# A change to a kernel

A Trainium2 kernel in raw Bass. Each change is traced through the code before it is run; then its result is given, and at the end why.

## The inputs

The reference program's inputs, by name, type and shape:

~~~text
x: float32 [32, 64, 1024]
cond_128: float32 [32, 128]
L0_cond_W0: float32 [128, 128]
L0_cond_b0: float32 [128]
L0_cond_W1: float32 [128, 128]
L0_cond_b1: float32 [128]
L0_cond_W2: float32 [128, 8]
L0_cond_b2: float32 [8]
L0_cond_weight: float32 [8, 64, 64, 1]
L0_cond_bias_k: float32 [8, 64]
L0_ffn_W_base: float32 [1024, 1024]
L0_ffn_gate_W: float32 [8, 1024]
L0_ffn_A: float32 [8, 8, 1024]
L0_ffn_B: float32 [8, 1024, 8]
~~~

## The kernel

This version passes the check below. Parts that the changes do not touch are left out, as marked.

~~~python
import concourse.bass as bass
from concourse import mybir
from contextlib import ExitStack
F32 = mybir.dt.float32
F32R = mybir.dt.float32r
U32 = mybir.dt.uint32
I32 = mybir.dt.int32
ACT = mybir.ActivationFunctionType
ALU = mybir.AluOpType
AX = mybir.AxisListType
P = 128
BATCH, CH, D = 32, 64, 1024
TOK = BATCH * CH
TILES = TOK // P
PAIRS = TILES // 2
KC = D // P
K = 8
E, R = 8, 8
ER = E * R
SCALING = 2.0
HID = 128
GZ = E + ER
OG = P // K // 2
NG = CH // OG
REP = P // K
AGG_BANK = 2
GS = 160
NAT = 4
G = 3
WIDTH = [364, 366, 366]
FIRST = [0, 364, 730]
NCOL = GZ + D
assert sum(WIDTH) == NCOL
SKIP = [GZ, 0, 0]
OUT0 = [0, WIDTH[0] - GZ, WIDTH[0] - GZ + WIDTH[1]]
OUTN = [WIDTH[0] - GZ, WIDTH[1], WIDTH[2]]
C_EMB, C_W0, C_W1, C_W2 = 0, 32, 160, 288
C_B0, C_B1, C_B2 = 296, 297, 298
C_MLP = 306
C_BK = 306
C_WL = C_BK + P
C_ALL = C_WL + NG * P
PC = 2
PIECES = G * KC // PC
PER_G = KC // PC
def build(nc, x, xt, wext, wn, bt, small, out):
    x_t = x.rearrange("b c h -> (b c) h").rearrange("(t p) h -> t p h", p=P)
    out_t = out.rearrange("b c h -> (b c) h").rearrange("(t p) h -> t p h", p=P)
    with ExitStack() as ctx:
        def sb(name, shape, dt=F32):
            return ctx.enter_context(nc.sbuf_tensor(name, shape, dt))
        def ps(name):
            return ctx.enter_context(nc.psum_tensor(name, [P, 512], F32))
        def sem(name):
            return ctx.enter_context(nc.semaphore(name))
# ... lines 56 to 62 left out
        w_sum = sb("w_sum", [P, NCOL])
        b_hi = sb("b_hi", [P, D], F32R)
        b_lo = sb("b_lo", [P, D], F32R)
        xt_raw = sb("xt_raw", [P, 2, D])
        xt_hi = sb("xt_hi", [P, 2, D], F32R)
        xt_lo = sb("xt_lo", [P, 2, D], F32R)
        x_nat = sb("x_nat", [P, 2, D])
# ... lines 70 to 75 left out
        bias = sb("bias", [P, TILES])
# ... lines 77 to 90 left out
        ident = sb("ident", [P, P])
# ... lines 92 to 101 left out
        weight = sb("weight", [P, 2])
        gate_a = sb("gate_a", [P, E])
        gate = sb("gate", [P, E])
        lora = sb("lora", [P, ER])
        lora_split = sb("lora_split", [P, 2, ER], F32R)
        lora_t = sb("lora_t", [P, P], F32R)
        z_ps = [ps(f"z_ps{g}") for g in range(G)]
        o_ps = [ps(f"o_ps{g}") for g in range(G)]
        t_ps = ps("t_ps")
        s_ps = ps("s_ps")
        mlp_loaded = sem("mlp_loaded")
        par_loaded = sem("par_loaded")
        bt_loaded = sem("bt_loaded")
# ... lines 115 to 117 left out
        xn_loaded = [sem("xn_loaded_even"), sem("xn_loaded_odd")]
        w_loaded = [sem(f"w_loaded{n}") for n in range(PIECES)]
        out_stored = [sem("out_stored_even"), sem("out_stored_odd")]
        consts = sem("consts")
# ... lines 122 to 124 left out
        expert_ready = sem("expert_ready")
# ... lines 126 to 137 left out
        w_hi_ready = sem("w_hi_ready")
        w_lo_ready = sem("w_lo_ready")
        g_part_ready = sem("g_part_ready")
        g_sum_mm = sem("g_sum_mm")
        g_sum_ready = sem("g_sum_ready")
        late_biased = sem("late_biased")
        wn_loaded = [sem(f"wn_loaded{n}") for n in range(NAT)]
        r_step = sem("r_step")
        diag_step = sem("diag_step")
        sum_mm = sem("sum_mm")
        sum_ready = sem("sum_ready")
        b_hi_ready = sem("b_hi_ready")
        b_lo_ready = sem("b_lo_ready")
        x_hi_ready = sem("x_hi_ready")
        x_lo_ready = sem("x_lo_ready")
        x0_hi_ready = sem("x0_hi_ready")
        x1_hi_ready = sem("x1_hi_ready")
        x01_lo_ready = sem("x01_lo_ready")
        x_biased = sem("x_biased")
        z_done = sem("z_done")
        z_hi_ready = sem("z_hi_ready")
        z_lo_ready = sem("z_lo_ready")
        blk_hi_ready = sem("blk_hi_ready")
        blk_lo_ready = sem("blk_lo_ready")
        o_done = sem("o_done")
        gate_step = sem("gate_step")
        ratio_ready = sem("ratio_ready")
        lora_t_mm = sem("lora_t_mm")
        lora_t_ready = sem("lora_t_ready")
        main_done = sem("main_done")
        evacuated = sem("evacuated")
        GATE_STEPS = 13
        Z_FIRST = [(0, 0), (1, 0), (0, 1), (0, 2), (1, 1), (1, 2)]
        agg_banks = [o_ps[1], o_ps[2], t_ps, z_ps[2]]
        def w_cols(w, g, k):
            at = KC * FIRST[g] + k * WIDTH[g]
            return w[:, at:at + WIDTH[g]]
        def piece(w, n):
            g, q = n // PER_G, n % PER_G
            at = KC * FIRST[g] + q * PC * WIDTH[g]
            return w[:, at:at + PC * WIDTH[g]]
        def x_half(half):
            return slice(half * D // 2, (half + 1) * D // 2)
        def z_at(t, g):
            return o_ps[0] if isinstance(t, int) and (t, g) == (0, 0) else z_ps[g]
        def z_place(t, g):
            if isinstance(t, int) and (t, g) in Z_FIRST:
                return Z_FIRST.index((t, g)) + 1
            return G * t + g + 1
        def z_cols(z, g):
            return z[:, FIRST[g]:FIRST[g] + WIDTH[g]]
        block = ctx.enter_context(nc.Block())
        @block.sync
        def _(sp):
            def load_xt(t, parity):
                sp.dma_start(xt_raw[:, parity, :], xt[t]).then_inc(xt_loaded[parity], 16)
            def load_xn(t, parity):
                sp.dma_start(x_nat[:, parity, :], x_t[t]).then_inc(xn_loaded[parity], 16)
            sp.dma_start(par[:, 0:C_MLP], small[:, 0:C_MLP]).then_inc(mlp_loaded, 16)
            def load_x01(t, half):
                cols = x_half(half)
                sp.dma_start(xt_raw[:, t, cols], xt[t][:, cols]).then_inc((x0_loaded, x1_loaded)[t][half], 16)
            def load_w(n):
                sp.dma_start(piece(w_raw, n), piece(wext, n)).then_inc(w_loaded[n], 16)
# ... lines 202 to 208 left out
            load_w(3)
            sp.dma_start(par[:, C_MLP:C_ALL], small[:, C_MLP:C_ALL]).then_inc(par_loaded, 16)
            for n in range(PER_G, PIECES):
                load_w(n)
            for half in range(2):
                sp.dma_start(out_sb[half * ER:(half + 1) * ER, 0, :], bt).then_inc(bt_loaded, 16)
            sp.wait_ge(x01_lo_ready, 3)
            load_xt(2, 0)
            load_xn(0, 0)
            load_xn(1, 1)
            def load_wn(n):
                sp.dma_start(w_nat[:, n % NAT, :], wn[n * P:(n + 1) * P, :]).then_inc(wn_loaded[n % NAT], 16)
            for n in range(NAT):
                load_wn(n)
            sp.wait_ge(x01_lo_ready, 4)
            load_xt(3, 1)
            for n in range(NAT, KC):
                sp.wait_ge(r_step, n - NAT + 1)
                load_wn(n)
            def step(j, parity, load_t=True, load=True, keep=False):
                t = 2 * j + parity
                if load_t:
                    sp.wait_ge(x_lo_ready, t - 2)
                    load_xt(t + 1, 1 - parity)
                sp.wait_ge(evacuated, G * t)
                if not keep:
                    sp.dma_start(out_t[t - 1], out_sb[:, 1 - parity, :]).then_inc(out_stored[1 - parity], 16)
                if load:
                    load_xn(t + 1, 1 - parity)
            step(0, 1, load_t=False, keep=True)
            step(1, 0, load_t=False, keep=True)
            sp.wait_ge(x_lo_ready, 1)
            load_xt(4, 0)
            for t in range(2):
# ... lines 243 to 257 left out
        def _(pool):
            nc.gpsimd.memset(ones[:, :], 1.0).then_inc(consts, 1)
            nc.gpsimd.memset(ones_r[:, :].bitcast(F32), 1.0).then_inc(ones_ready, 1)
            nc.gpsimd.memset(ident32[:, :], 0.0).then_inc(consts, 1)
            nc.gpsimd.memset(group_mask[:, :], 1.0).then_inc(consts, 1)
            nc.gpsimd.memset(ident[:, :], 0.0).then_inc(consts, 1)
            nc.gpsimd.memset(ones_32[:, :], 1.0).then_inc(ones32_ready, 1)
            nc.gpsimd.memset(blk_hi[:, :, :].bitcast(U32), 0).then_inc(zeros_ready, 1)
            nc.gpsimd.memset(blk_lo[:, :, :].bitcast(U32), 0).then_inc(zeros_ready, 1)
            pool.wait_ge(consts, 4)
            nc.gpsimd.affine_select(out=ident32[:, :], in_=ident32[:, :], compare_op=ALU.not_equal, fill=1.0,
                                    base=0, pattern=[[-1, BATCH]], channel_multiplier=1).then_inc(consts, 1)
            nc.gpsimd.affine_select(out=group_mask[:, :], in_=group_mask[:, :], compare_op=ALU.is_ge, fill=0.0,
                                    base=0, pattern=[[-K, REP]], channel_multiplier=1).then_inc(consts, 1)
            pool.wait_ge(consts, 6)
            nc.gpsimd.affine_select(out=group_mask[:, :], in_=group_mask[:, :], compare_op=ALU.is_ge, fill=0.0,
                                    base=K - 1, pattern=[[K, REP]], channel_multiplier=-1).then_inc(consts, 1)
            nc.gpsimd.affine_select(out=ident[:, :], in_=ident[:, :], compare_op=ALU.not_equal, fill=1.0,
                                    base=0, pattern=[[-1, P]], channel_multiplier=1).then_inc(consts, 1)
            nc.gpsimd.iota(expert_i[:, :], pattern=[[1, E]], base=0, channel_multiplier=0).then_inc(consts, 1)
            pool.wait_ge(consts, 9)
            nc.gpsimd.tensor_copy(expert_no[:, :], expert_i[:, :]).then_inc(expert_ready, 1)
            def x_low(t, parity):
                pool.wait_ge(x_hi_ready, t)
                nc.gpsimd.tensor_tensor(xt_lo[:, parity, :], xt_raw[:, parity, :],
                                        xt_hi[:, parity, :].bitcast(F32), ALU.subtract).then_inc(x_lo_ready, 1)
            def diagonal(n):
                pool.wait_ge(r_step, n + 1)
                nc.gpsimd.tensor_scalar(r_diag[:, n, :], ident[:, :], r_col[:, n:n + 1], None,
                                        ALU.mult).then_inc(diag_step, 1)
            pool.wait_ge(consts, 8)
            for n in range(4):
                diagonal(n)
            x_low(2, 0)
            for n in range(4, KC):
                diagonal(n)
            x_low(3, 1)
            with pool.Fori(2, PAIRS) as j:
                x_low(2 * j, 0)
                x_low(2 * j + 1, 1)
        @block.scalar
        def _(act):
            def x1_high(half):
                cols = x_half(half)
                act.wait_ge(x1_loaded[half], 16)
                nc.scalar.activation(xt_hi[:, 1, cols], xt_raw[:, 1, cols],
                                     ACT.Copy).then_inc((x1_hi_ready, x_hi_ready)[half], 1)
            def x_high(j, parity, first=False):
                t = 2 * j + parity
                act.wait_ge(xt_loaded[parity], j * 16)
                act.wait_ge(z_done, z_place(0, G - 1) if first else G * (t - 1))
                nc.scalar.activation(xt_hi[:, parity, :], xt_raw[:, parity, :], ACT.Copy).then_inc(x_hi_ready, 1)
            def w_high(n):
                act.wait_ge(w_loaded[n], 16)
                nc.scalar.activation(piece(w_hi, n), piece(w_raw, n), ACT.Copy).then_inc(w_hi_ready, 1)
            def z_high(t, g, first=False):
                act.wait_ge(z_done, z_place(t, g))
                if not first:
                    act.wait_ge(o_done, G * (t - 1) + g + 1)
                nc.scalar.activation(z_cols(z_hi, g), z_at(t, g)[:, 0:WIDTH[g]], ACT.Copy).then_inc(z_hi_ready, 1)
            def block_high(t, parity, first=False):
                if not first:
                    act.wait_ge(o_done, G * (t - 1))
                for s in range(2):
                    rows = slice(CH * s, CH * (s + 1))
                    nc.scalar.activation(blk_hi[rows, parity, rows],
                                         agg[rows, bass.ds(t, 1), :].rearrange("p t c -> p (t c)"),
                                         ACT.Copy).then_inc(blk_hi_ready, 1)
            def row_sum(n):
                act.wait_ge(wn_loaded[n % NAT], 16 * (n // NAT + 1))
                nc.scalar.activation(w_nat[:, n % NAT, :], w_nat[:, n % NAT, :], ACT.Copy,
                                     accum_out=r_col[:, n:n + 1]).then_inc(r_step, 1)
            def sum_copy(h):
                act.wait_ge(sum_mm, h + 1)
                cols = x_half(h)
                nc.scalar.activation(w_sum[:, GZ + cols.start:GZ + cols.stop], s_ps[:, :],
                                     ACT.Copy).then_inc(sum_ready, 1)
            def step(j, parity, last=False, sums=False):
                t = 2 * j + parity
                z_high(t - 1, 2)
                act.wait_ge(lora_t_mm, t)
                nc.scalar.activation(lora_t[:, :], t_ps[:, 0:P], ACT.Copy).then_inc(lora_t_ready, 1)
                if sums:
                    sum_copy(0)
                if not last:
                    x_high(j + parity, 1 - parity)
                z_high(t, 0)
                block_high(t, parity)
                if last:
                    ratio_exp(t)
                    z_high(t, 1)
                else:
                    z_high(t, 1)
                    ratio_exp(t)
            def ratio_exp(t):
                act.wait_ge(gate_step, GATE_STEPS * t + 3)
                nc.scalar.activation(ratio[:, 0:1], top[:, 0:1], ACT.Exp, bias=top[:, 1:2],
                                     scale=-1.0).then_inc(ratio_ready, 1)
# ... lines 356 to 372 left out
            for g in range(NG // AGG_BANK):
                act.wait_ge(agg_mm, g + 1)
                n = AGG_BANK * OG
                src = agg_banks[g][:, 0:n * TILES].rearrange("p (o t) -> p t o", o=n)
                nc.scalar.activation(agg[:, :, n * g:n * (g + 1)], src, ACT.Copy).then_inc(agg_ready, 1)
            act.wait_ge(zeros_ready, 2)
            act.wait_ge(agg_ready, NG // AGG_BANK)
            block_high(0, 0, first=True)
            for n in range(2 * PER_G + 1, PIECES):
                w_high(n)
            z_high(0, 1, first=True)
            act.wait_ge(g_sum_mm, 1)
            nc.scalar.activation(w_sum[:, 0:GZ], s_ps[:, GS:GS + GZ], ACT.Copy).then_inc(g_sum_ready, 1)
            act.wait_ge(consts, 8)
            nc.scalar.activation(ident_r[:, :], ident[:, :], ACT.Copy).then_inc(ident_ready, 1)
            ratio_exp(0)
            act.wait_ge(bt_loaded, 32)
            nc.scalar.activation(b_hi[:, :], out_sb[:, 0, :], ACT.Copy).then_inc(b_hi_ready, 1)
            z_high(0, 2, first=True)
            x_high(1, 0, first=True)
            z_high(1, 0)
            row_sum(0)
            act.wait_ge(lora_t_mm, 1)
            nc.scalar.activation(lora_t[:, :], t_ps[:, 0:P], ACT.Copy).then_inc(lora_t_ready, 1)
            block_high(1, 1, first=True)
            row_sum(1)
            z_high(1, 1)
            row_sum(2)
            row_sum(3)
            ratio_exp(1)
# ... lines 403 to 408 left out
            step(1, 1)
            with act.Fori(2, PAIRS - 1) as j:
                step(j, 0)
                step(j, 1)
            step(PAIRS - 1, 0)
            step(PAIRS - 1, 1, last=True)
            act.wait_ge(lora_t_mm, TILES)
            nc.scalar.activation(lora_t[:, :], t_ps[:, 0:P], ACT.Copy).then_inc(lora_t_ready, 1)
            z_high(TILES - 1, 2)
        @block.vector
        def _(dve):
            def x_low(t, half):
                cols = x_half(half)
                nc.vector.tensor_tensor(xt_lo[:, t, cols], xt_raw[:, t, cols],
                                        xt_hi[:, t, cols].bitcast(F32), ALU.subtract).then_inc(x01_lo_ready, 1)
            def w_low(n):
                dve.wait_ge(w0_hi_ready if n == 0 else w_hi_ready, max(n, 1))
                nc.vector.tensor_tensor(piece(w_lo, n), piece(w_raw, n), piece(w_hi, n).bitcast(F32),
                                        ALU.subtract).then_inc(w_lo_ready, 1)
            def z_low(t, g):
                dve.wait_ge(z_hi_ready, G * t + g + 1)
                nc.vector.tensor_tensor(z_cols(z_lo, g), z_at(t, g)[:, 0:WIDTH[g]], z_cols(z_hi, g).bitcast(F32),
                                        ALU.subtract).then_inc(z_lo_ready, 1)
            def block_low(t, parity):
                dve.wait_ge(blk_hi_ready, 2 * t + 2)
                for s in range(2):
                    rows = slice(CH * s, CH * (s + 1))
                    nc.vector.tensor_tensor(blk_lo[rows, parity, rows],
                                            agg[rows, bass.ds(t, 1), :].rearrange("p t c -> p (t c)"),
                                            blk_hi[rows, parity, rows].bitcast(F32),
                                            ALU.subtract).then_inc(blk_lo_ready, 1)
            def x_bias(j, parity, cols=slice(0, D)):
                t = 2 * j + parity
                dve.wait_ge(xn_loaded[parity], (j + 1) * 16)
                nc.vector.scalar_tensor_tensor(x_nat[:, parity, cols], w_sum[:, GZ + cols.start:GZ + cols.stop],
                                               bias[:, bass.ds(t, 1)], x_nat[:, parity, cols],
                                               ALU.mult, ALU.add).then_inc(x_biased, 1)
            def gating(t):
                base = GATE_STEPS * t
                dve.wait_ge(o_done, G * t + 1)
                nc.vector.scalar_tensor_tensor(logits[:, :], w_sum[:, 0:E], bias[:, bass.ds(t, 1)],
                                               o_ps[0][:, 0:E], ALU.mult, ALU.add).then_inc(gate_step, 1)
                dve.wait_ge(gate_step, base + 1)
                nc.vector.scalar_tensor_tensor(z_a[:, :], w_sum[:, E:GZ], bias[:, bass.ds(t, 1)],
                                               o_ps[0][:, E:GZ], ALU.mult, ALU.add).then_inc(gate_step, 1)
                nc.vector.max(top[:, :], logits[:, :]).then_inc(gate_step, 1)
                dve.wait_ge(ratio_ready, t + 1)
                nc.vector.tensor_scalar(denom[:, :], ratio[:, :], 1.0, 1.0 / SCALING,
                                        ALU.add, ALU.mult).then_inc(gate_step, 1)
                nc.vector.max_index(top_at[:, :], top[:, :], logits[:, :]).then_inc(gate_step, 1)
                dve.wait_ge(gate_step, base + 4)
                nc.vector.reciprocal(weight[:, 0:1], denom[:, :]).then_inc(gate_step, 1)
                dve.wait_ge(gate_step, base + 5)
                nc.vector.tensor_tensor(onehot[:, :, :], expert_no[:, None, :].to_broadcast([P, 2, E]),
                                        top_at[:, 0:2, None].to_broadcast([P, 2, E]),
                                        ALU.is_equal).then_inc(gate_step, 1)
                dve.wait_ge(gate_step, base + 6)
                nc.vector.tensor_tensor(weight[:, 1:2], weight[:, 0:1], ratio[:, :],
                                        ALU.mult).then_inc(gate_step, 1)
                dve.wait_ge(gate_step, base + 7)
                nc.vector.tensor_scalar(gate_a[:, :], onehot[:, 0, :], weight[:, 0:1], None,
                                        ALU.mult).then_inc(gate_step, 1)
                dve.wait_ge(gate_step, base + 9)
                nc.vector.scalar_tensor_tensor(gate[:, :], onehot[:, 1, :], weight[:, 1:2], gate_a[:, :],
                                               ALU.mult, ALU.add).then_inc(gate_step, 1)
                dve.wait_ge(gate_step, base + 10)
                nc.vector.tensor_tensor(lora[:, :].rearrange("p (e r) -> p e r", r=R),
                                        z_a[:, :].rearrange("p (e r) -> p e r", r=R),
                                        gate[:, :, None].to_broadcast([P, E, R]),
                                        ALU.mult).then_inc(gate_step, 1)
                dve.wait_ge(gate_step, base + 11)
                nc.vector.tensor_copy(lora_split[:, 0, :], lora[:, :]).then_inc(gate_step, 1)
                dve.wait_ge(gate_step, base + 12)
                nc.vector.tensor_tensor(lora_split[:, 1, :], lora[:, :], lora_split[:, 0, :].bitcast(F32),
                                        ALU.subtract).then_inc(gate_step, 1)
            def add_out(j, parity, first=False, groups=range(G), early=False):
                t = 2 * j + parity
                if early:
                    dve.wait_ge(xn_loaded[parity], 16)
                else:
                    dve.wait_ge(x_biased, t - 1)
                if not first:
                    dve.wait_ge(out_stored[parity], j * 16)
                for g in groups:
                    cols = slice(OUT0[g], OUT0[g] + OUTN[g])
                    dve.wait_ge(main_done, G * t + g + 1)
                    nc.vector.tensor_tensor(out_sb[:, parity, cols], o_ps[g][:, SKIP[g]:SKIP[g] + OUTN[g]],
                                            x_nat[:, parity, cols], ALU.add).then_inc(evacuated, 1)
            def late_bias(t):
                nc.vector.scalar_tensor_tensor(out_sb[:, t, :], w_sum[:, GZ:NCOL], bias[:, t:t + 1], out_sb[:, t, :],
                                               ALU.mult, ALU.add).then_inc(late_biased, 1)
            def step(j, parity, early=False, last=False):
                t = 2 * j + parity
                z_low(t - 1, 2)
                if not early:
                    x_bias(j, parity)
                z_low(t, 0)
                block_low(t, parity)
                add_out(j - 1 + parity, 1 - parity, first=early, early=early)
                if early:
                    z_low(t, 1)
                    gating(t)
                    dve.wait_ge(sum_ready, 2)
                    late_bias(0)
                    dve.wait_ge(evacuated, 2 * G)
                    late_bias(1)
                    x_bias(j, parity)
                elif last:
                    gating(t)
                    z_low(t, 1)
                else:
                    z_low(t, 1)
                    gating(t)
            def x0_high(half):
                cols = x_half(half)
                dve.wait_ge(x0_loaded[half], 16)
                nc.vector.tensor_copy(xt_hi[:, 0, cols], xt_raw[:, 0, cols]).then_inc(x0_hi_ready, 1)
                dve.wait_ge(x0_hi_ready, half + 1)
            x0_high(0)
            x_low(0, 0)
# ... lines 529 to 552 left out
            for s in range(2):
                rows = slice(CH * s, CH * (s + 1))
                att_s = att_t[rows, :].rearrange("p (t s) -> p t s", s=2)[:, :, s]
                nc.vector.tensor_tensor(att_diag[rows, :, :],
                                        group_mask[rows, OG * s:OG * (s + 1), None].to_broadcast([CH, OG, TILES]),
                                        att_s[:, None, :].to_broadcast([CH, OG, TILES]),
                                        ALU.mult).then_inc(diag_ready, 1)
            nc.vector.tensor_reduce(g_part[:, :],
                                    w_raw[:, 0:KC * WIDTH[0]].rearrange("p (k c) -> p c k", k=KC)[:, 0:GZ, :],
                                    AX.X, ALU.add).then_inc(g_part_ready, 1)
            for n in range(PER_G, 2 * PER_G):
                w_low(n)
            dve.wait_ge(bias_mm, 1)
            for s in range(2):
                rows = slice(CH * s, CH * (s + 1))
                src = s_ps[rows, 128:128 + BATCH].rearrange("p (t s) -> p t s", s=2)[:, :, s]
                nc.vector.tensor_copy(bias[rows, :], src).then_inc(bias_ready, 1)
            z_low(0, 0)
            w_low(2 * PER_G)
            block_low(0, 0)
            for n in range(2 * PER_G + 1, PIECES):
                w_low(n)
            z_low(0, 1)
            dve.wait_ge(expert_ready, 1)
            dve.wait_ge(bias_ready, 2)
            dve.wait_ge(g_sum_ready, 1)
            gating(0)
            dve.wait_ge(b_hi_ready, 1)
            nc.vector.tensor_tensor(b_lo[:, :], out_sb[:, 0, :], b_hi[:, :].bitcast(F32),
                                    ALU.subtract).then_inc(b_lo_ready, 1)
            def first_tile_out(g):
                cols = slice(OUT0[g], OUT0[g] + OUTN[g])
                dve.wait_ge(main_done, g + 1)
                nc.vector.tensor_tensor(out_sb[:, 0, cols], o_ps[g][:, SKIP[g]:SKIP[g] + OUTN[g]],
                                        x_nat[:, 0, cols], ALU.add).then_inc(evacuated, 1)
            z_low(0, 2)
            z_low(1, 0)
            block_low(1, 1)
            dve.wait_ge(xn_loaded[0], 16)
            first_tile_out(0)
            first_tile_out(1)
            z_low(1, 1)
            gating(1)
            first_tile_out(2)
            step(1, 0, early=True)
            step(1, 1)
            with dve.Fori(2, PAIRS - 1) as j:
                step(j, 0)
                step(j, 1)
            step(PAIRS - 1, 0)
            step(PAIRS - 1, 1, last=True)
            add_out(PAIRS - 1, 1, groups=range(1))
            z_low(TILES - 1, G - 1)
            add_out(PAIRS - 1, 1, groups=range(1, G - 1))
            cols = slice(OUT0[G - 1], D)
            dve.wait_ge(o_done, G * TILES)
            nc.vector.tensor_tensor(out_sb[:, 1, cols], o_ps[G - 1][:, 0:WIDTH[G - 1]], x_nat[:, 1, cols],
                                    ALU.add).then_inc(evacuated, 1)
        @block.tensor
        def _(pe):
            def z_group(t, parity, g, chunks=range(KC), by_piece=False, bank_free=False):
                if not bank_free:
                    pe.wait_ge(z_lo_ready, G * (t - 1) + g + 1)
                for k in chunks:
                    if by_piece and k % PC == 0:
                        pe.wait_ge(w_lo_ready, PER_G * g + k // PC + 1)
                    hi = xt_hi[:, parity, k * P:(k + 1) * P]
                    lo = xt_lo[:, parity, k * P:(k + 1) * P]
                    dst = z_at(t, g)[:, 0:WIDTH[g]]
                    nc.tensor.matmul(dst, hi, w_cols(w_hi, g, k), start=(k == 0), stop=False)
                    nc.tensor.matmul(dst, hi, w_cols(w_lo, g, k), start=False, stop=False)
                    last = nc.tensor.matmul(dst, lo, w_cols(w_hi, g, k), start=False, stop=(k == KC - 1))
                if k == KC - 1:
                    last.then_inc(z_done, 1)
            def o_group(t, parity, g, bank_free=False, start=True):
                pe.wait_ge(z_hi_ready, G * t + g + 1)
                if g == 0:
                    pe.wait_ge(blk_lo_ready, 2 * (t + 1))
                if not bank_free:
                    pe.wait_ge(evacuated, G * (t - 1) + g + 1)
                dst = o_ps[g][:, 0:WIDTH[g]]
                nc.tensor.matmul(dst, blk_hi[:, parity, :], z_cols(z_hi, g), start=start, stop=False,
                                 skip_group_check=True)
                nc.tensor.matmul(dst, blk_lo[:, parity, :], z_cols(z_hi, g), start=False, stop=False,
                                 skip_group_check=True)
                pe.wait_ge(z_lo_ready, G * t + g + 1)
                nc.tensor.matmul(dst, blk_hi[:, parity, :], z_cols(z_lo, g), start=False, stop=not start,
                                 skip_group_check=True).then_inc(o_done, 1)
            def lora_groups(t, groups=range(G)):
                pe.wait_ge(lora_t_ready, t + 1)
                for g in groups:
                    cols = slice(OUT0[g], OUT0[g] + OUTN[g])
                    dst = o_ps[g][:, SKIP[g]:SKIP[g] + OUTN[g]]
                    nc.tensor.matmul(dst, lora_t[:, :], b_hi[:, cols], start=False, stop=False,
                                     skip_group_check=True)
                    nc.tensor.matmul(dst, lora_t[:, :], b_lo[:, cols], start=False, stop=True,
                                     skip_group_check=True).then_inc(main_done, 1)
            def transpose_lora(t):
                pe.wait_ge(gate_step, GATE_STEPS * (t + 1))
                nc.tensor.matmul(t_ps[:, 0:P], lora_split[:, :, :].rearrange("p a c -> p (a c)"), ident_r[:, :],
                                 start=True, stop=True).then_inc(lora_t_mm, 1)
            def row_sums(h):
                if h > 0:
                    pe.wait_ge(sum_ready, h)
                pe.wait_ge(diag_step, 4 * (h + 1))
                nc.tensor.matmul(s_ps[:, :], ones_32[:, :],
                                 r_diag[:, 4 * h:4 * (h + 1), :].rearrange("p n c -> p (n c)"),
                                 start=True, stop=True).then_inc(sum_mm, 1)
            def step(j, parity, sums=False):
                t = 2 * j + parity
                pe.wait_ge(x_lo_ready, t - 1)
                if sums:
                    z_group(t, parity, 0, chunks=range(PC))
                    transpose_lora(t - 1)
                    z_group(t, parity, 0, chunks=range(PC, KC), bank_free=True)
                else:
                    z_group(t, parity, 0)
                o_group(t - 1, 1 - parity, 2)
                lora_groups(t - 1)
                z_group(t, parity, 1)
                o_group(t, parity, 0)
                z_group(t, parity, 2)
                if sums:
                    row_sums(1)
                o_group(t, parity, 1)
                transpose_lora(t)
            def warm(n):
                for _ in range(n):
                    nc.tensor.matmul(t_ps[:, :], ones_r[:, :], ones_r[:, None, :].to_broadcast([P, 4, P]),
                                     start=True, stop=True)
# ... lines 683 to 699 left out
            def first_z(t, q):
                pe.wait_ge(x01_lo_ready, 1 + t + 2 * (q // 2))
                z_group(t, t, 0, chunks=range(PC * q, PC * (q + 1)), by_piece=True, bank_free=True)
# ... lines 703 to 723 left out
                                      att_diag[:, :, :].rearrange("p o t -> p (o t)"), start=True, stop=True)
                if g % AGG_BANK == AGG_BANK - 1:
                    mm.then_inc(agg_mm, 1)
            z_group(0, 0, 1, by_piece=True, bank_free=True)
            pe.wait_ge(bias_ready, 2)
            pe.wait_ge(ones32_ready, 1)
            pe.wait_ge(g_part_ready, 1)
            nc.tensor.matmul(s_ps[:, GS:GS + GZ], ones_32[:, :], g_part[:, :], start=True, stop=True).then_inc(g_sum_mm, 1)
            pe.wait_ge(agg_ready, NG // AGG_BANK)
            pe.wait_ge(z_lo_ready, 1)
            o_group(0, 0, 0, bank_free=True)
            z_group(0, 0, 2, by_piece=True, bank_free=True)
            o_group(0, 0, 1, bank_free=True)
            z_group(1, 1, 1, chunks=range(KC - 2))
            pe.wait_ge(ident_ready, 1)
            transpose_lora(0)
            z_group(1, 1, 1, chunks=range(KC - 2, KC), bank_free=True)
            o_group(0, 0, 2, bank_free=True)
            pe.wait_ge(b_lo_ready, 1)
            lora_groups(0)
            z_group(1, 1, 2, chunks=range(PC))
            o_group(1, 1, 0)
            z_group(1, 1, 2, chunks=range(PC, KC), bank_free=True)
            o_group(1, 1, 1)
            pe.wait_ge(g_sum_ready, 1)
            row_sums(0)
            step(1, 0, sums=True)
            step(1, 1)
            with pe.Fori(2, PAIRS - 1) as j:
                step(j, 0)
                step(j, 1)
            step(PAIRS - 1, 0)
            t = TILES - 1
            pe.wait_ge(x_lo_ready, t - 1)
            z_group(t, 1, 0)
            o_group(t - 1, 0, 2)
# ... lines 760 to 764 left out
            o_group(t, 1, 1)
            transpose_lora(t)
            z_group(t, 1, 2, chunks=range(KC // 2, KC), bank_free=True)
            lora_groups(t, groups=range(G - 1))
            pe.wait_ge(evacuated, G * t)
            dst = o_ps[G - 1][:, 0:WIDTH[G - 1]]
            nc.tensor.matmul(dst, lora_t[:, :], b_hi[:, OUT0[G - 1]:D], start=True, stop=False,
                             skip_group_check=True)
            nc.tensor.matmul(dst, lora_t[:, :], b_lo[:, OUT0[G - 1]:D], start=False, stop=False,
                             skip_group_check=True)
            o_group(t, 1, G - 1, start=False)
def kernel(**inputs):
    import numpy as np
    import concourse.bacc as bacc
    from concourse import mybir as mb
    from concourse.bass_utils import run_bass_kernel_spmd
    a = {k: np.asarray(v) for k, v in inputs.items()}
    wt = np.concatenate([a["L0_ffn_gate_W"], a["L0_ffn_A"].reshape(ER, D), a["L0_ffn_W_base"]], axis=0).T
    wt = wt.reshape(KC, P, NCOL).transpose(1, 0, 2)
    wext = np.concatenate([wt[:, :, f:f + n].reshape(P, KC * n) for f, n in zip(FIRST, WIDTH)], axis=1)
    bt = a["L0_ffn_B"].transpose(0, 2, 1).reshape(ER, D)
    small = np.zeros((P, C_ALL), np.float32)
    small[:, C_EMB:C_EMB + BATCH] = a["cond_128"].T
    small[:, C_W0:C_W0 + HID] = a["L0_cond_W0"]
    small[:, C_W1:C_W1 + HID] = a["L0_cond_W1"]
    small[:, C_W2:C_W2 + K] = a["L0_cond_W2"]
    small[:, C_B0] = a["L0_cond_b0"]
    small[:, C_B1] = a["L0_cond_b1"]
    small[0, C_B2:C_B2 + K] = a["L0_cond_b2"]
    for s in range(2):
        small[0:K, C_BK + CH * s:C_BK + CH * (s + 1)] = a["L0_cond_bias_k"]
    wl = a["L0_cond_weight"].reshape(K, NG, OG, CH).transpose(2, 0, 1, 3).reshape(CH, NG, CH)
    for s in range(2):
        view = small[CH * s:CH * (s + 1), C_WL:C_ALL]
        for g in range(NG):
            view[:, P * g + CH * s:P * g + CH * (s + 1)] = wl[:, g]
    xt = a["x"].reshape(TILES, P, KC, P).transpose(0, 3, 2, 1).reshape(TILES, P, D)
    nc = bacc.Bacc("TRN2", target_bir_lowering=False, num_devices=1)
    arrays = {"x_in": a["x"], "xt_in": xt, "wext_in": wext, "wn_in": a["L0_ffn_W_base"], "bt_in": bt, "small_in": small}
    arrays = {k: np.ascontiguousarray(v) for k, v in arrays.items()}
    aps = [nc.dram_tensor(k, v.shape, mb.dt.from_np(v.dtype), kind="ExternalInput").ap() for k, v in arrays.items()]
    out = nc.dram_tensor("out_0", (BATCH, CH, D), mb.dt.float32, kind="ExternalOutput").ap()
    build(nc, *aps, out)
    r = run_bass_kernel_spmd(nc, [arrays], core_ids=[0])
    return r.results[0]["out_0"]
~~~

## The check

Each version is built for the chip and then run in the instruction-level simulator with its race detector on. The run must end, and the outputs must be finite and agree with the reference within bounds. A version can fail by a data race, a semaphore race, a deadlock, NaN or inf, wrong values, a read of memory that it has not written, or a refusal by the build. The simulator fills memory that was never written with NaN and refuses most reads of bytes that still belong to an earlier tile.

## Change 1, to the kernel above

~~~diff
--- before.py
+++ after.py
@@ -25,7 +25,9 @@
 REP = P // K
 AGG_BANK = 2
 GS = 160
-NAT = 4
+TS = 256
+ROW_HI, ROW_LO = 64, 96
+NAT = 3
 G = 3
 WIDTH = [364, 366, 366]
 FIRST = [0, 364, 730]
@@ -105,6 +107,10 @@
         lora = sb("lora", [P, ER])
         lora_split = sb("lora_split", [P, 2, ER], F32R)
         lora_t = sb("lora_t", [P, P], F32R)
+        lora_b = sb("lora_b", [P, P], F32R)
+        bias_row = sb("bias_row", [P, TILES, P])
+        bias_t_hi = sb("bias_t_hi", [TILES, P], F32R)
+        bias_t_lo = sb("bias_t_lo", [TILES, P], F32R)
         z_ps = [ps(f"z_ps{g}") for g in range(G)]
         o_ps = [ps(f"o_ps{g}") for g in range(G)]
         t_ps = ps("t_ps")
@@ -141,6 +147,13 @@
         g_sum_mm = sem("g_sum_mm")
         g_sum_ready = sem("g_sum_ready")
         late_biased = sem("late_biased")
+        bias_t_mm = sem("bias_t_mm")
+        bias_t_hi_ready = sem("bias_t_hi_ready")
+        bias_t_lo_ready = sem("bias_t_lo_ready")
+        row_zeroed = sem("row_zeroed")
+        row_loaded = sem("row_loaded")
+        row_hi_ready = sem("row_hi_ready")
+        row_lo_ready = sem("row_lo_ready")
         wn_loaded = [sem(f"wn_loaded{n}") for n in range(NAT)]
         r_step = sem("r_step")
         diag_step = sem("diag_step")
@@ -153,7 +166,6 @@
         x0_hi_ready = sem("x0_hi_ready")
         x1_hi_ready = sem("x1_hi_ready")
         x01_lo_ready = sem("x01_lo_ready")
-        x_biased = sem("x_biased")
         z_done = sem("z_done")
         z_hi_ready = sem("z_hi_ready")
         z_lo_ready = sem("z_lo_ready")
@@ -222,6 +234,14 @@
                 load_wn(n)
             sp.wait_ge(x01_lo_ready, 4)
             load_xt(3, 1)
+            sp.wait_ge(row_zeroed, 1)
+            sp.wait_ge(bias_t_hi_ready, 1)
+            for row in (ROW_HI, ROW_LO):
+                sp.dma_start(bias_row[row:row + 1, :, :],
+                             bias_t_hi[:, :].bitcast(F32)).then_inc(row_loaded, 16)
+            sp.wait_ge(bias_t_lo_ready, 1)
+            sp.dma_start(bias_row[ROW_HI + 1:ROW_HI + 2, :, :],
+                         bias_t_lo[:, :].bitcast(F32)).then_inc(row_loaded, 16)
             for n in range(NAT, KC):
                 sp.wait_ge(r_step, n - NAT + 1)
                 load_wn(n)
@@ -277,24 +297,16 @@
             nc.gpsimd.iota(expert_i[:, :], pattern=[[1, E]], base=0, channel_multiplier=0).then_inc(consts, 1)
             pool.wait_ge(consts, 9)
             nc.gpsimd.tensor_copy(expert_no[:, :], expert_i[:, :]).then_inc(expert_ready, 1)
-            def x_low(t, parity):
-                pool.wait_ge(x_hi_ready, t)
-                nc.gpsimd.tensor_tensor(xt_lo[:, parity, :], xt_raw[:, parity, :],
-                                        xt_hi[:, parity, :].bitcast(F32), ALU.subtract).then_inc(x_lo_ready, 1)
             def diagonal(n):
                 pool.wait_ge(r_step, n + 1)
                 nc.gpsimd.tensor_scalar(r_diag[:, n, :], ident[:, :], r_col[:, n:n + 1], None,
                                         ALU.mult).then_inc(diag_step, 1)
             pool.wait_ge(consts, 8)
-            for n in range(4):
+            pool.wait_ge(expert_ready, 1)
+            nc.gpsimd.memset(bias_row[ROW_HI:P, :, :], 0.0).then_inc(row_zeroed, 1)
+            pool.wait_ge(row_zeroed, 1)
+            for n in range(KC):
                 diagonal(n)
-            x_low(2, 0)
-            for n in range(4, KC):
-                diagonal(n)
-            x_low(3, 1)
-            with pool.Fori(2, PAIRS) as j:
-                x_low(2 * j, 0)
-                x_low(2 * j + 1, 1)
         @block.scalar
         def _(act):
             def x1_high(half):
@@ -329,14 +341,27 @@
                                      accum_out=r_col[:, n:n + 1]).then_inc(r_step, 1)
             def sum_copy(h):
                 act.wait_ge(sum_mm, h + 1)
+                act.wait_ge(b_lo_ready, 1)
                 cols = x_half(h)
+                nc.scalar.activation(b_lo[ROW_LO:ROW_LO + 1, cols], s_ps[ROW_LO:ROW_LO + 1, :],
+                                     ACT.Copy).then_inc(row_hi_ready, 1)
+                nc.scalar.activation(b_lo[ROW_HI:ROW_HI + 2, cols], s_ps[ROW_HI:ROW_HI + 2, :],
+                                     ACT.Copy).then_inc(row_hi_ready, 1)
                 nc.scalar.activation(w_sum[:, GZ + cols.start:GZ + cols.stop], s_ps[:, :],
                                      ACT.Copy).then_inc(sum_ready, 1)
+            def lora_copy(t, biased=True):
+                act.wait_ge(lora_t_mm, t + 1)
+                nc.scalar.activation(lora_t[:, :], t_ps[:, 0:P], ACT.Copy).then_inc(lora_t_ready, 1)
+                nc.scalar.activation(lora_b[0:ER, :], t_ps[0:ER, 0:P], ACT.Copy).then_inc(lora_t_ready, 1)
+                if biased:
+                    act.wait_ge(row_loaded, 48)
+                    nc.scalar.activation(lora_b[ROW_HI:P, :],
+                                         bias_row[ROW_HI:P, bass.ds(t, 1), :].rearrange("p t c -> p (t c)"),
+                                         ACT.Copy).then_inc(lora_t_ready, 1)
             def step(j, parity, last=False, sums=False):
                 t = 2 * j + parity
                 z_high(t - 1, 2)
-                act.wait_ge(lora_t_mm, t)
-                nc.scalar.activation(lora_t[:, :], t_ps[:, 0:P], ACT.Copy).then_inc(lora_t_ready, 1)
+                lora_copy(t - 1, biased=not sums)
                 if sums:
                     sum_copy(0)
                 if not last:
@@ -381,6 +406,8 @@
             for n in range(2 * PER_G + 1, PIECES):
                 w_high(n)
             z_high(0, 1, first=True)
+            act.wait_ge(bias_t_mm, 1)
+            nc.scalar.activation(bias_t_hi[:, :], s_ps[0:TILES, TS:TS + P], ACT.Copy).then_inc(bias_t_hi_ready, 1)
             act.wait_ge(g_sum_mm, 1)
             nc.scalar.activation(w_sum[:, 0:GZ], s_ps[:, GS:GS + GZ], ACT.Copy).then_inc(g_sum_ready, 1)
             act.wait_ge(consts, 8)
@@ -392,8 +419,7 @@
             x_high(1, 0, first=True)
             z_high(1, 0)
             row_sum(0)
-            act.wait_ge(lora_t_mm, 1)
-            nc.scalar.activation(lora_t[:, :], t_ps[:, 0:P], ACT.Copy).then_inc(lora_t_ready, 1)
+            lora_copy(0, biased=False)
             block_high(1, 1, first=True)
             row_sum(1)
             z_high(1, 1)
@@ -412,8 +438,7 @@
                 step(j, 1)
             step(PAIRS - 1, 0)
             step(PAIRS - 1, 1, last=True)
-            act.wait_ge(lora_t_mm, TILES)
-            nc.scalar.activation(lora_t[:, :], t_ps[:, 0:P], ACT.Copy).then_inc(lora_t_ready, 1)
+            lora_copy(TILES - 1)
             z_high(TILES - 1, 2)
         @block.vector
         def _(dve):
@@ -437,12 +462,16 @@
                                             agg[rows, bass.ds(t, 1), :].rearrange("p t c -> p (t c)"),
                                             blk_hi[rows, parity, rows].bitcast(F32),
                                             ALU.subtract).then_inc(blk_lo_ready, 1)
-            def x_bias(j, parity, cols=slice(0, D)):
-                t = 2 * j + parity
-                dve.wait_ge(xn_loaded[parity], (j + 1) * 16)
-                nc.vector.scalar_tensor_tensor(x_nat[:, parity, cols], w_sum[:, GZ + cols.start:GZ + cols.stop],
-                                               bias[:, bass.ds(t, 1)], x_nat[:, parity, cols],
-                                               ALU.mult, ALU.add).then_inc(x_biased, 1)
+            def x_low_next(t, parity):
+                dve.wait_ge(x_hi_ready, t)
+                nc.vector.tensor_tensor(xt_lo[:, parity, :], xt_raw[:, parity, :],
+                                        xt_hi[:, parity, :].bitcast(F32), ALU.subtract).then_inc(x_lo_ready, 1)
+            def row_low(h):
+                cols = x_half(h)
+                dve.wait_ge(row_hi_ready, 2 * h + 1)
+                nc.vector.tensor_tensor(b_lo[ROW_LO:ROW_LO + 1, cols], s_ps[ROW_LO:ROW_LO + 1, :],
+                                        b_lo[ROW_LO:ROW_LO + 1, cols].bitcast(F32),
+                                        ALU.subtract).then_inc(row_lo_ready, 1)
             def gating(t):
                 base = GATE_STEPS * t
                 dve.wait_ge(o_done, G * t + 1)
@@ -481,12 +510,9 @@
                 dve.wait_ge(gate_step, base + 12)
                 nc.vector.tensor_tensor(lora_split[:, 1, :], lora[:, :], lora_split[:, 0, :].bitcast(F32),
                                         ALU.subtract).then_inc(gate_step, 1)
-            def add_out(j, parity, first=False, groups=range(G), early=False):
+            def add_out(j, parity, first=False, groups=range(G)):
                 t = 2 * j + parity
-                if early:
-                    dve.wait_ge(xn_loaded[parity], 16)
-                else:
-                    dve.wait_ge(x_biased, t - 1)
+                dve.wait_ge(xn_loaded[parity], (j + 1) * 16)
                 if not first:
                     dve.wait_ge(out_stored[parity], j * 16)
                 for g in groups:
@@ -497,28 +523,28 @@
             def late_bias(t):
                 nc.vector.scalar_tensor_tensor(out_sb[:, t, :], w_sum[:, GZ:NCOL], bias[:, t:t + 1], out_sb[:, t, :],
                                                ALU.mult, ALU.add).then_inc(late_biased, 1)
-            def step(j, parity, early=False, last=False):
+            def step(j, parity, early=False, late=False, last=False):
                 t = 2 * j + parity
                 z_low(t - 1, 2)
-                if not early:
-                    x_bias(j, parity)
-                z_low(t, 0)
-                block_low(t, parity)
-                add_out(j - 1 + parity, 1 - parity, first=early, early=early)
-                if early:
-                    z_low(t, 1)
-                    gating(t)
+                if late:
+                    row_low(1)
                     dve.wait_ge(sum_ready, 2)
                     late_bias(0)
                     dve.wait_ge(evacuated, 2 * G)
                     late_bias(1)
-                    x_bias(j, parity)
-                elif last:
+                if not last:
+                    x_low_next(t + 1, 1 - parity)
+                z_low(t, 0)
+                block_low(t, parity)
+                add_out(j - 1 + parity, 1 - parity, first=early)
+                if last:
                     gating(t)
                     z_low(t, 1)
                 else:
                     z_low(t, 1)
                     gating(t)
+                if early:
+                    row_low(0)
             def x0_high(half):
                 cols = x_half(half)
                 dve.wait_ge(x0_loaded[half], 16)
@@ -573,6 +599,9 @@
             for n in range(2 * PER_G + 1, PIECES):
                 w_low(n)
             z_low(0, 1)
+            dve.wait_ge(bias_t_hi_ready, 1)
+            nc.vector.tensor_tensor(bias_t_lo[:, :], s_ps[0:TILES, TS:TS + P], bias_t_hi[:, :].bitcast(F32),
+                                    ALU.subtract).then_inc(bias_t_lo_ready, 1)
             dve.wait_ge(expert_ready, 1)
             dve.wait_ge(bias_ready, 2)
             dve.wait_ge(g_sum_ready, 1)
@@ -588,6 +617,7 @@
             z_low(0, 2)
             z_low(1, 0)
             block_low(1, 1)
+            x_low_next(2, 0)
             dve.wait_ge(xn_loaded[0], 16)
             first_tile_out(0)
             first_tile_out(1)
@@ -595,7 +625,7 @@
             gating(1)
             first_tile_out(2)
             step(1, 0, early=True)
-            step(1, 1)
+            step(1, 1, late=True)
             with dve.Fori(2, PAIRS - 1) as j:
                 step(j, 0)
                 step(j, 1)
@@ -638,15 +668,17 @@
                 pe.wait_ge(z_lo_ready, G * t + g + 1)
                 nc.tensor.matmul(dst, blk_hi[:, parity, :], z_cols(z_lo, g), start=False, stop=not start,
                                  skip_group_check=True).then_inc(o_done, 1)
-            def lora_groups(t, groups=range(G)):
-                pe.wait_ge(lora_t_ready, t + 1)
+            def lora_pair(dst, cols, biased, start=False):
+                rows = slice(0, P if biased else ER)
+                nc.tensor.matmul(dst, lora_t[:, :], b_hi[:, cols], start=start, stop=False, skip_group_check=True)
+                return nc.tensor.matmul(dst, lora_b[rows, :], b_lo[rows, cols], start=False, stop=not start,
+                                        skip_group_check=True)
+            def lora_groups(t, groups=range(G), copies=None):
+                pe.wait_ge(lora_t_ready, copies or 3 * t + 1)
                 for g in groups:
                     cols = slice(OUT0[g], OUT0[g] + OUTN[g])
                     dst = o_ps[g][:, SKIP[g]:SKIP[g] + OUTN[g]]
-                    nc.tensor.matmul(dst, lora_t[:, :], b_hi[:, cols], start=False, stop=False,
-                                     skip_group_check=True)
-                    nc.tensor.matmul(dst, lora_t[:, :], b_lo[:, cols], start=False, stop=True,
-                                     skip_group_check=True).then_inc(main_done, 1)
+                    lora_pair(dst, cols, copies is None).then_inc(main_done, 1)
             def transpose_lora(t):
                 pe.wait_ge(gate_step, GATE_STEPS * (t + 1))
                 nc.tensor.matmul(t_ps[:, 0:P], lora_split[:, :, :].rearrange("p a c -> p (a c)"), ident_r[:, :],
@@ -654,11 +686,12 @@
             def row_sums(h):
                 if h > 0:
                     pe.wait_ge(sum_ready, h)
+                    pe.wait_ge(row_lo_ready, h)
                 pe.wait_ge(diag_step, 4 * (h + 1))
                 nc.tensor.matmul(s_ps[:, :], ones_32[:, :],
                                  r_diag[:, 4 * h:4 * (h + 1), :].rearrange("p n c -> p (n c)"),
                                  start=True, stop=True).then_inc(sum_mm, 1)
-            def step(j, parity, sums=False):
+            def step(j, parity, sums=False, late=False):
                 t = 2 * j + parity
                 pe.wait_ge(x_lo_ready, t - 1)
                 if sums:
@@ -668,7 +701,10 @@
                 else:
                     z_group(t, parity, 0)
                 o_group(t - 1, 1 - parity, 2)
-                lora_groups(t - 1)
+                if late:
+                    pe.wait_ge(row_lo_ready, 2)
+                    pe.wait_ge(row_hi_ready, 4)
+                lora_groups(t - 1, copies=4 if sums else None)
                 z_group(t, parity, 1)
                 o_group(t, parity, 0)
                 z_group(t, parity, 2)
@@ -727,6 +763,8 @@
             z_group(0, 0, 1, by_piece=True, bank_free=True)
             pe.wait_ge(bias_ready, 2)
             pe.wait_ge(ones32_ready, 1)
+            pe.wait_ge(consts, 8)
+            nc.tensor.matmul(s_ps[0:TILES, TS:TS + P], bias[:, :], ident[:, :], start=True, stop=True).then_inc(bias_t_mm, 1)
             pe.wait_ge(g_part_ready, 1)
             nc.tensor.matmul(s_ps[:, GS:GS + GZ], ones_32[:, :], g_part[:, :], start=True, stop=True).then_inc(g_sum_mm, 1)
             pe.wait_ge(agg_ready, NG // AGG_BANK)
@@ -740,15 +778,16 @@
             z_group(1, 1, 1, chunks=range(KC - 2, KC), bank_free=True)
             o_group(0, 0, 2, bank_free=True)
             pe.wait_ge(b_lo_ready, 1)
-            lora_groups(0)
+            lora_groups(0, copies=2)
             z_group(1, 1, 2, chunks=range(PC))
             o_group(1, 1, 0)
             z_group(1, 1, 2, chunks=range(PC, KC), bank_free=True)
             o_group(1, 1, 1)
             pe.wait_ge(g_sum_ready, 1)
+            pe.wait_ge(bias_t_lo_ready, 1)
             row_sums(0)
             step(1, 0, sums=True)
-            step(1, 1)
+            step(1, 1, late=True)
             with pe.Fori(2, PAIRS - 1) as j:
                 step(j, 0)
                 step(j, 1)
@@ -768,10 +807,7 @@
             lora_groups(t, groups=range(G - 1))
             pe.wait_ge(evacuated, G * t)
             dst = o_ps[G - 1][:, 0:WIDTH[G - 1]]
-            nc.tensor.matmul(dst, lora_t[:, :], b_hi[:, OUT0[G - 1]:D], start=True, stop=False,
-                             skip_group_check=True)
-            nc.tensor.matmul(dst, lora_t[:, :], b_lo[:, OUT0[G - 1]:D], start=False, stop=False,
-                             skip_group_check=True)
+            lora_pair(dst, slice(OUT0[G - 1], D), True, start=True)
             o_group(t, 1, G - 1, start=False)
 def kernel(**inputs):
     import numpy as np
~~~

### Trace

1. The hunks, in order.
 - Constants: TS=256, ROW_HI=64, ROW_LO=96; NAT goes from 4 to 3 (`w_nat` slots and `wn_loaded`).
 - New SBUF: `lora_b`, `bias_row` [128,16,128], `bias_t_hi`, `bias_t_lo`. Seven semaphores are added and `x_biased` is removed.
 - SP: three row DMAs into `bias_row`, placed before the remaining `load_wn`.
 - Pool: `x_low` goes; a memset of `bias_row[64:128]` comes; all eight diagonals run in one loop.
 - ACT: `sum_copy` also writes rows of `b_lo`; `lora_copy` is added; a `bias_t_hi` copy is taken from `s_ps[0:16, 256:384]`.
 - DVE: `x_bias` goes; `x_low_next`, `row_low` and the `bias_t_lo` subtract come; `late_bias` moves to step(1,1).
 - PE: `lora_pair`, new counts on `lora_t_ready`, and a transposing matmul into `s_ps[0:16, 256:384]` ahead of the `g_sum` matmul.

2. NAT=3. SP loads n=0..2, then n=3 after `r_step` 1 into slot 0, and n=7 after `r_step` 5 into slot 1. `row_sum(3)` waits for `wn_loaded[0]` >= 32 and `row_sum(7)` for `wn_loaded[1]` >= 48. Each slot's previous reader is row_sum(n-3), which the `r_step` wait covers.

3. `lora_t_ready` counts. Tile 0 adds 2 (unbiased) and tile 1 adds 2, for a total of 4; tile 2 adds 3, giving 7. PE waits for 2, then 4, then 3t+1: 7 at t=2, 10 at t=3, 46 at t=15. These match exactly. ACT rewrites `lora_t` and `lora_b` for t only after `lora_t_mm` t+1, whose matmul PE issues after lora_groups(t-1). Matmuls complete in program order, so the earlier reads are finished.

4. Could `lora_b` rows 64..127 be read unwritten? With `copies` given, `rows = slice(0, ER)`, so tiles 0 and 1 read only rows 0..63. Tile 2 is the first biased tile, and its ACT copy follows `row_loaded` 48. The Pool memset covers rows 64..127 and SP waits for `row_zeroed` before the DMAs. Every row is written first.

5. Arithmetic. Rows 64 and 96 of `bias_row` hold bias high and row 65 holds bias low. `b_lo` rows 64 and 65 hold sum high; row 96 holds the sum remainder after `row_low`. The products are bh·sh + bl·sh + bh·sl; the other rows multiply zeros by finite `b_lo`. The dropped lo·b_lo LoRA product is second order. Values look sound.

6. `x_low` moves to DVE. `x_hi_ready` is 1 after tile 1, 2 after tile 2, and t after tile t; `x_low_next(t)` waits for t. `x_high` itself waits until tile t-2's z groups are done, which frees `xt_lo`. SP's `wait_ge(x_lo_ready, t - 2)` still means tile t-1 has been split. Step 14 produces tile 15, and the last step skips the split.

7. Deadlock around step(1,0)? DVE waits for `x_hi_ready` 3, which ACT gives after lora_copy(1) and sum_copy(0). lora_copy(1) needs gating(1), which precedes step(1,0) on DVE. sum_copy(0) needs `diag_step` 4, hence row_sum(3) and load_wn(3). SP reaches load_wn(3) after `bias_t_lo_ready`, which comes before gating(0) on DVE. No cycle there. row_sums(1) needs `row_lo_ready` 1 after gating(2); gating(2) needs o_group(2,0,0), which PE issues earlier. The lines around the ACT `sum_copy(1)` are left out.

8. `row_low(0)` waits only for `row_hi_ready` 1 while ACT may still be reading `s_ps`. DVE reaches it after `x_low_next(3, 1)`, which needs `x_hi_ready` 3 from an ACT instruction queued after `sum_copy(0)`; ACT's queue is strict FIFO. For h=1, `z_low(2,2)` ahead of it needs z_high(2,2) of ACT's step(1,1), but where `sum_copy(1)` stands is not printed.

9. `late_bias`. It precedes `add_out` for tile 2 in step(1,1), and that add waits for `out_stored[0]` 16. The SP lines that wait on `late_biased` are left out.

10. `s_ps` during setup. `s_ps` is a single [128,512] fp32 tensor, exactly one 2 KiB bank. PE issues
`matmul(s_ps[0:TILES, TS:TS + P], ...).then_inc(bias_t_mm, 1)`
then `pe.wait_ge(g_part_ready, 1)`, then
`matmul(s_ps[:, GS:GS + GZ], ones_32..., g_part...)`.
ACT does `act.wait_ge(bias_t_mm, 1)` and reads `s_ps[0:TILES, TS:TS + P]`. Is the second matmul held until that read ends? `g_part` is made on DVE before the w_low pieces PER_G..2·PER_G-1, and z_group(0,0,1) needs those pieces through `w_lo_ready`. So `g_part_ready` is already 1 when PE passes the first matmul, and the wait holds nothing.

11. The columns are disjoint: 160..231 written, 256..383 read. But the read's partitions 0..15 lie in quadrant 0, and the write covers all four quadrants of the same bank. The Trainium skill's PSUM page says two engines in one bank × quadrant at once raise `PSUM_COLLISION`, disjoint columns included, and that guards must go by bank × quadrant. No semaphore runs from `bias_t_hi_ready` to the `g_sum` matmul. PE waits for `bias_t_lo_ready` only before `row_sums(0)`, much later. Both accesses become ready when `bias_t_mm` arrives, so an overlap is likely as well as unordered.

12. A second pair on this bank: after `bias_t_hi_ready`, DVE reads `s_ps[0:16, 256:384]` for `bias_t_lo`, while ACT's next instruction reads `s_ps[:, 160:232]` after `g_sum_mm`. Nothing orders these two. Read against read collides too. The `g_sum` write itself is also unordered with the DVE read.

13. Operands and space. ACT and DVE accesses start at partitions 0, 64 or 96; each DVE subtract has one PSUM input. The DMA from `bias_t_hi` [16,128] to [1,16,128] moves equal byte counts; whether the builder accepts the differing ranks is not stated. The net SBUF growth is 9728 - 4096 = 5632 bytes per partition, and the total cannot be formed from the printed lines.

14. Weighing. Counts, values and lifetimes close. The certain gap is step 10: a PE write and an ACT read in one PSUM bank and quadrant with no order, followed by the DVE/ACT pair. It is met early, before any output. The forecast is a race report on the `s_ps` bank; the doubt is whether disjoint columns are reported.

Verdict before the run: it fails with a data race (chance of passing: 30 in 100).

### Result

The version failed with a data race.

~~~text
PsumBankConflict: PSUM bank conflict (core 0): Activation READ(s_ps) and the earlier PE WRITE(s_ps) both use PSUM bank 7, partitions 0-31, and nothing orders them: the earlier instruction is PE instruction #100 and engine Activation is only synchronized with PE instructions through #99.
Prior Instruction I-1239 :  PE Matmult wait:S[g_part_ready]>=1 out=[dt.float32@s_ps_set+160:[[512, 128], [1, 72]]] in=[dt.float32@g_part_set:[[72, 128], [1, 72]], dt.float32@ones_32_set:[[128, 128], [1, 128]]] start_tensor_calc=True stop_tensor_calc=True tile_size=(128, 128) tile_position=(0, 0)  update:S[g_sum_mm]++1
Current Instruction I-269 : ACT Activation wait:S[bias_t_mm]>=1 out=[dt.float32r@bias_t_hi_set:[[128, 16], [1, 128]]] in=[dt.float32@s_ps_set+256:[[512, 16], [1, 128]], 0, 1, 0] func=ActivationFunctionType.Copy  update:S[bias_t_hi_ready]++1
~~~

## Trying a fix

Steps 10 to 12 found this fault: PE #100 is the `g_sum` write at column 160, and ACT's read at 256 is ordered only after #99. Waiting for `bias_t_lo_ready` covers both bias readers. `row_low` needs `sum_ready` against ACT's whole-bank read, as step 8 suspected.

~~~diff
--- before.py
+++ after.py
@@ -470,4 +470,5 @@
                 cols = x_half(h)
                 dve.wait_ge(row_hi_ready, 2 * h + 1)
+                dve.wait_ge(sum_ready, h + 1)
                 nc.vector.tensor_tensor(b_lo[ROW_LO:ROW_LO + 1, cols], s_ps[ROW_LO:ROW_LO + 1, :],
                                         b_lo[ROW_LO:ROW_LO + 1, cols].bitcast(F32),
@@ -767,4 +768,5 @@
             nc.tensor.matmul(s_ps[0:TILES, TS:TS + P], bias[:, :], ident[:, :], start=True, stop=True).then_inc(bias_t_mm, 1)
             pe.wait_ge(g_part_ready, 1)
+            pe.wait_ge(bias_t_lo_ready, 1)
             nc.tensor.matmul(s_ps[:, GS:GS + GZ], ones_32[:, :], g_part[:, :], start=True, stop=True).then_inc(g_sum_mm, 1)
             pe.wait_ge(agg_ready, NG // AGG_BANK)
~~~

The `g_sum` write now follows the ACT read and the DVE read, and ACT's read of `g_sum` follows `g_sum_mm`, so all are ordered. The new PE wait needs `z_low(0, 1)`, fed by `z_group(0, 0, 1)` and weight loads that precede it, so no cycle shows. `row_low` waits only for the end of a `sum_copy` already running. The left-out place of `sum_copy(1)` and a fault hidden later remain the risk. Chance of passing: 83 in 100.

The patched version passed the check.

The run confirms that the listed conflict is gone; the patched version was not run on a chip. The patch cures the fault. "`row_low` needs `sum_ready`" is too strong: for h=0, `x_hi_ready` 3 already ordered it, so there that hunk only makes order explicit; for h=1 its need rests on the left-out place of `sum_copy(1)`, and the run does not test the two hunks apart. Later matmuls in PE's queue now also wait for the bias reads. Ordering ACT after `g_sum_mm` and DVE after `g_sum_ready` would be another place.

## Why change 1 failed

The deciding rule is the Trainium skill's PSUM page: order accesses by bank × quadrant, not by address. Before the change, the only printed ACT read of `s_ps` in this stretch came after `act.wait_ge(g_sum_mm, 1)`, and DVE's bias copies from `s_ps` were ordered before the `g_sum` matmul by `pe.wait_ge(bias_ready, 2)`.

On a chip an overlap raises `PSUM_COLLISION` and can return wrong data, by the same page. This is harm, not run.

The trace in hindsight. The trace's forecast was right, and steps 10 and 11 decided it. The recounted `lora_t_ready` totals (2, 4, 7, 10, 46) hold. Step 13 is loose where it says that each DVE subtract has one PSUM input: `x_low_next` has none, so the bound is at most one. Step 11's likely overlap is not shown: the `g_sum` matmul does not wait on `bias_t_mm`, ACT's copy is queued behind `z_high(0, 1)`, and the message reports a missing order, not an overlap in time.

Step 12's second pair, DVE's `bias_t_lo` read against ACT's `w_sum` read and the `g_sum` write, is not named by the message; the patched version orders it by holding the `g_sum` matmul until `bias_t_lo_ready`. Step 8 left `row_low(1)` open because the place of `sum_copy(1)` is not printed. No printed ACT line from `step(1, 1)` on calls it, so it likely stands ahead of the `z_high(2, 2)` that `z_low(2, 2)` waits for; the patched version's `sum_ready` wait makes that order explicit.

Step 13's 4096 bytes assume the unprinted shape of `w_nat`. Its doubt about the DMA ranks, and step 14's about disjoint columns, are settled: the build accepted the ranks, and disjoint columns are reported.

To carry over. When a change adds an access to a PSUM bank already in use, check that it is ordered against every other engine's access to the same bank and quadrant, reads and disjoint columns included; the semaphore of an earlier matmul does not cover the next one.
